# Router phase: the per-row shift of the graph-branch normalisation moved from the Vector engine to TensorE and PSUM, with ScalarE, GpSimd and Vector handshakes rewired

A Trainium2 kernel in raw Bass, reviewed for correctness before it was run.

## The reference

~~~python
import numpy as np
import jax
import jax.numpy as jnp
def _softmax(x, axis=-1):
    return jax.nn.softmax(x, axis=axis)
def _gelu(x):
    return jax.nn.gelu(x, approximate=True)
def _silu(x):
    return jax.nn.silu(x)
def _sigmoid(x):
    return jax.nn.sigmoid(x)
def _layernorm(x, axis=-1, eps=1e-05):
    m = jnp.mean(x, axis=axis, keepdims=True)
    v = jnp.var(x, axis=axis, keepdims=True)
    return (x - m) / jnp.sqrt(v + eps)
def _scatter_add(tgt, idx, src, axis=0):
    return tgt.at[idx].add(src)
def _segment_sum(src, seg, n):
    return jax.ops.segment_sum(src, seg, n)
kernel_name = 'mk_gps_d1_gnn_r8_a39a78'
def setup_inputs(seed: int=0):
    np.random.seed(seed)
    _w = jnp.asarray
    def _rec_inputs():
        import jax
        import jax.numpy as jnp
        _gk = jax.random.key(seed)
        x = -0.0003713 + 1 * jax.random.normal(jax.random.fold_in(_gk, 1), (6250, 256), jnp.float32)
        src = jax.random.randint(jax.random.fold_in(_gk, 2), (100000,), 0, 6250, jnp.int32)
        dst = jnp.minimum((6250 * jax.random.uniform(jax.random.fold_in(_gk, 3), (100000,)) ** 2.0).astype(jnp.int32), 49999)
        _o = jnp.argsort(dst, stable=True)
        src = src[_o]
        dst = dst[_o]
        return (x, src, dst)
    x, src, dst = _rec_inputs()
    def _L0_gnn_setup():
        import jax, jax.numpy as jnp
        import numpy as np
        N, E, IN, OUT = (6250, 100000, 256, 256)
        EPS = 1e-05
        key = jax.random.key(seed)
        k1, k2, k3 = jax.random.split(key, 3)
        x = jax.random.normal(k1, (N, IN), dtype=jnp.float32)
        edge_index = jax.random.randint(k2, (2, E), 0, N, dtype=jnp.int64)
        batch = jnp.zeros((N,), dtype=jnp.int64)
        scale = jnp.sqrt(2.0 / (IN + OUT)).astype(jnp.float32)
        W = jax.random.normal(k3, (IN, OUT), dtype=jnp.float32) * scale
        conv_bias = jnp.zeros((OUT,), dtype=jnp.float32)
        ln_weight = jnp.ones((OUT,), dtype=jnp.float32)
        ln_bias = jnp.zeros((OUT,), dtype=jnp.float32)
        prelu_a = jnp.full((1,), 0.25, dtype=jnp.float32)
        return {'x': x, 'edge_index': edge_index, 'batch': batch, 'W': W, 'conv_bias': conv_bias, 'ln_weight': ln_weight, 'ln_bias': ln_bias, 'prelu_a': prelu_a}
    _L0_gnn_all = _L0_gnn_setup()
    _L0_gnn_in = {k: v for k, v in _L0_gnn_all.items() if k in ('W', 'conv_bias', 'ln_weight', 'ln_bias', 'prelu_a')}
    del _L0_gnn_all
    def _L0_mix_setup():
        import jax, jax.numpy as jnp
        import numpy as np
        DIM = 256
        HEADS = 4
        DIM_HEAD = 32
        NUM_MEM = 4
        HIDDEN = HEADS * DIM_HEAD
        SCALE = DIM_HEAD ** (-0.5)
        def rmsnorm(x, g):
            n = jnp.linalg.norm(x, axis=-1, keepdims=True)
            return x / jnp.maximum(n, 1e-12) * g * x.shape[-1] ** 0.5
        key = jax.random.key(seed)
        ks = jax.random.split(key, 8)
        B, N = (4, 2048)
        return {'x': jax.random.normal(ks[0], (B, N, DIM), jnp.float32), 't': jax.random.normal(ks[1], (B,), jnp.float32), 'w_qkv': jax.random.normal(ks[2], (DIM, 3 * HIDDEN), jnp.float32) * 0.02, 'mem_kv': jax.random.normal(ks[3], (2, HEADS, DIM_HEAD, NUM_MEM), jnp.float32), 'w_out': jax.random.normal(ks[4], (HIDDEN, DIM), jnp.float32) * 0.02, 'b_out': jnp.zeros((DIM,), jnp.float32), 'g_out': jnp.ones((DIM,), jnp.float32), 'g_pre': jnp.ones((DIM,), jnp.float32)}
    _L0_mix_all = _L0_mix_setup()
    _L0_mix_in = {k: v for k, v in _L0_mix_all.items() if k in ('t', 'w_qkv', 'mem_kv', 'w_out', 'b_out', 'g_out', 'g_pre')}
    del _L0_mix_all
    def _L0_ffn_setup():
        import jax, jax.numpy as jnp
        import numpy as np
        E = 8
        K = 2
        D = 256
        H = 512
        DOUT = 256
        EPS = 1e-05
        key = jax.random.key(seed)
        ks = jax.random.split(key, 9)
        s = 0.02
        return {'x': jax.random.normal(ks[0], (4, 1024, D), jnp.float32), 'gamma': 1.0 + 0.05 * jax.random.normal(ks[1], (D,), jnp.float32), 'beta': 0.05 * jax.random.normal(ks[2], (D,), jnp.float32), 'Wr': 0.01 * jax.random.normal(ks[3], (D, E), jnp.float32), 'br': jnp.zeros((E,), jnp.float32), 'W1': s * jax.random.normal(ks[4], (E, D, H), jnp.float32), 'b1': s * jax.random.normal(ks[5], (E, H), jnp.float32), 'W2': s * jax.random.normal(ks[6], (E, H, DOUT), jnp.float32), 'b2': s * jax.random.normal(ks[7], (E, DOUT), jnp.float32)}
    _L0_ffn_all = _L0_ffn_setup()
    _L0_ffn_in = {k: v for k, v in _L0_ffn_all.items() if k in ('gamma', 'beta', 'Wr', 'br', 'W1', 'b1', 'W2', 'b2')}
    del _L0_ffn_all
    return {'x': x, 'src': src, 'dst': dst, 'L0_gnn_W': _L0_gnn_in['W'], 'L0_gnn_conv_bias': _L0_gnn_in['conv_bias'], 'L0_gnn_ln_weight': _L0_gnn_in['ln_weight'], 'L0_gnn_ln_bias': _L0_gnn_in['ln_bias'], 'L0_gnn_prelu_a': _L0_gnn_in['prelu_a'], 'L0_mix_t': _L0_mix_in['t'], 'L0_mix_w_qkv': _L0_mix_in['w_qkv'], 'L0_mix_mem_kv': _L0_mix_in['mem_kv'], 'L0_mix_w_out': _L0_mix_in['w_out'], 'L0_mix_b_out': _L0_mix_in['b_out'], 'L0_mix_g_out': _L0_mix_in['g_out'], 'L0_mix_g_pre': _L0_mix_in['g_pre'], 'L0_ffn_gamma': _L0_ffn_in['gamma'], 'L0_ffn_beta': _L0_ffn_in['beta'], 'L0_ffn_Wr': _L0_ffn_in['Wr'], 'L0_ffn_br': _L0_ffn_in['br'], 'L0_ffn_W1': _L0_ffn_in['W1'], 'L0_ffn_b1': _L0_ffn_in['b1'], 'L0_ffn_W2': _L0_ffn_in['W2'], 'L0_ffn_b2': _L0_ffn_in['b2']}
def reference(x, src, dst, L0_gnn_W, L0_gnn_conv_bias, L0_gnn_ln_weight, L0_gnn_ln_bias, L0_gnn_prelu_a, L0_mix_t, L0_mix_w_qkv, L0_mix_mem_kv, L0_mix_w_out, L0_mix_b_out, L0_mix_g_out, L0_mix_g_pre, L0_ffn_gamma, L0_ffn_beta, L0_ffn_Wr, L0_ffn_br, L0_ffn_W1, L0_ffn_b1, L0_ffn_W2, L0_ffn_b2):
    import jax
    import jax.numpy as jnp
    def _L0_gnn_ref(x, edge_index, batch, W, conv_bias, ln_weight, ln_bias, prelu_a):
        import jax, jax.numpy as jnp
        import numpy as np
        N, E, IN, OUT = (6250, 100000, 256, 256)
        EPS = 1e-05
        n = x.shape[0]
        src, dst = (edge_index[0], edge_index[1])
        loop = jnp.arange(n, dtype=src.dtype)
        src_f = jnp.concatenate([src, loop])
        dst_f = jnp.concatenate([dst, loop])
        h = x @ W
        deg = jax.ops.segment_sum(jnp.ones_like(dst_f, dtype=h.dtype), dst_f, num_segments=n)
        dinv = jax.lax.rsqrt(deg)
        norm = dinv[src_f] * dinv[dst_f]
        out = jax.ops.segment_sum(h[src_f] * norm[:, None], dst_f, num_segments=n) + conv_bias
        mu = out.mean()
        xc = out - mu
        std = jnp.sqrt((xc * xc).mean())
        y = xc / (std + EPS) * ln_weight + ln_bias
        return jnp.where(y >= 0, y, prelu_a * y)
    def _L0_mix_ref(x, t, w_qkv, mem_kv, w_out, b_out, g_out, g_pre):
        import jax, jax.numpy as jnp
        import numpy as np
        DIM = 256
        HEADS = 4
        DIM_HEAD = 32
        NUM_MEM = 4
        HIDDEN = HEADS * DIM_HEAD
        SCALE = DIM_HEAD ** (-0.5)
        def rmsnorm(x, g):
            n = jnp.linalg.norm(x, axis=-1, keepdims=True)
            return x / jnp.maximum(n, 1e-12) * g * x.shape[-1] ** 0.5
        b, n, c = x.shape
        xn = rmsnorm(x, g_pre)
        qkv = xn @ w_qkv
        q, k, v = jnp.split(qkv, 3, axis=-1)
        def to_heads(z):
            return z.reshape(b, n, HEADS, DIM_HEAD).transpose(0, 2, 3, 1)
        q, k, v = map(to_heads, (q, k, v))
        mk = jnp.broadcast_to(mem_kv[0], (b, HEADS, DIM_HEAD, NUM_MEM))
        mv = jnp.broadcast_to(mem_kv[1], (b, HEADS, DIM_HEAD, NUM_MEM))
        k = jnp.concatenate([mk, k], axis=-1)
        v = jnp.concatenate([mv, v], axis=-1)
        q = jax.nn.softmax(q, axis=-2) * SCALE
        k = jax.nn.softmax(k, axis=-1)
        context = jnp.einsum('bhdn,bhen->bhde', k, v)
        out = jnp.einsum('bhde,bhdn->bhen', context, q)
        out = out.transpose(0, 3, 1, 2).reshape(b, n, HIDDEN)
        out = rmsnorm(out @ w_out + b_out, g_out)
        return out + x
    def _L0_ffn_ref(x, gamma, beta, Wr, br, W1, b1, W2, b2):
        import jax, jax.numpy as jnp
        import numpy as np
        E = 8
        K = 2
        D = 256
        H = 512
        DOUT = 256
        EPS = 1e-05
        mu = jnp.mean(x, axis=-1, keepdims=True)
        var = jnp.mean(jnp.square(x - mu), axis=-1, keepdims=True)
        xn = (x - mu) * jax.lax.rsqrt(var + EPS) * gamma + beta
        logits = jnp.einsum('bsd,de->bse', xn, Wr) + br
        top_vals, top_idx = jax.lax.top_k(logits, K)
        w = jax.nn.softmax(top_vals, axis=-1)
        w_full = jnp.einsum('bsk,bske->bse', w, jax.nn.one_hot(top_idx, E, dtype=w.dtype))
        y = jnp.zeros(x.shape[:-1] + (DOUT,), x.dtype)
        for e in range(E):
            h = jax.nn.gelu(jnp.einsum('bsd,dh->bsh', xn, W1[e]) + b1[e], approximate=False)
            y_e = jnp.einsum('bsh,hd->bsd', h, W2[e]) + b2[e]
            y = y + y_e * w_full[..., e, None]
        return y
    edge_index = jnp.stack([src, dst])
    batch0 = jnp.zeros((6250,), jnp.int32)
    xn = _layernorm(x, axis=-1)
    x = x + _L0_gnn_ref(xn, edge_index, batch0, L0_gnn_W, L0_gnn_conv_bias, L0_gnn_ln_weight, L0_gnn_ln_bias, L0_gnn_prelu_a) + _L0_mix_ref(xn[None], L0_mix_t, L0_mix_w_qkv, L0_mix_mem_kv, L0_mix_w_out, L0_mix_b_out, L0_mix_g_out, L0_mix_g_pre)[0]
    x = x + _L0_ffn_ref(_layernorm(x, axis=-1)[None], L0_ffn_gamma, L0_ffn_beta, L0_ffn_Wr, L0_ffn_br, L0_ffn_W1, L0_ffn_b1, L0_ffn_W2, L0_ffn_b2)[0]
    return x
_drawn_inputs = setup_inputs
def setup_inputs(seed=0):
    import zlib
    import numpy as np
    out = dict(_drawn_inputs(seed))
    spreads = {'L0_gnn_conv_bias': (0.0, 0.1),
     'L0_gnn_ln_weight': (1.0, 0.2),
     'L0_gnn_ln_bias': (0.0, 0.1),
     'L0_mix_b_out': (0.0, 0.1),
     'L0_mix_g_out': (1.0, 0.2),
     'L0_mix_g_pre': (1.0, 0.6),
     'L0_ffn_br': (0.0, 0.384)}
    factors = {'L0_mix_w_qkv': 8.0,
     'L0_mix_mem_kv': 8.0,
     'L0_mix_w_out': 8.0,
     'L0_ffn_gamma': 8.0,
     'L0_ffn_beta': 8.0,
     'L0_ffn_Wr': 3.719,
     'L0_ffn_b1': 23.891,
     'L0_ffn_b2': 8.0}
    for name, (base, spread) in spreads.items():
        noise = np.random.default_rng([zlib.crc32(name.encode()), seed]).standard_normal(out[name].shape)
        drawn = base * np.exp(spread * noise) if base else spread * noise
        out[name] = jnp.asarray(drawn.astype(out[name].dtype))
    for name, factor in factors.items():
        out[name] = (out[name] * factor).astype(out[name].dtype)
    return out
~~~

## The kernel before

This version passed the check below.

Parts that the change does not touch are left out, as marked.

~~~python
import concourse.bass as bass
from concourse import mybir
from contextlib import ExitStack
f32, i32, bf16 = mybir.dt.float32, mybir.dt.int32, mybir.dt.bfloat16
ALU, ACT, AX = mybir.AluOpType, mybir.ActivationFunctionType, mybir.AxisListType
P = 128
N, E, D = 6250, 100000, 256
NX, HID, EPS = 8, 512, 1e-5
HEADS, DH, MEM = 4, 32, 4
KC = D // P
HC = HID // P
T = -(-N // P)
TAIL = N - (T - 1) * P
NP = T * P
GC = 4
GE = GC * P
NG = -(-E // GE)
GH = NG // 2
WIN = 96
NC = NG * GC
OHC = 14
OHB = NC // OHC
ACCW = (N // WIN + 1) * WIN + 16
assert ACCW >= N + WIN and NG == 2 * GH and NG == 4 * T and NC % (2 * OHC) == 0 and T % 4 == 1
PADNODE = 8191
SW = -(-N // WIN)
NTILE = (2 * N + NX * (P - 1)) // P
NSTEP = NTILE + 1
assert (NTILE - 1) % 4 == 0
IB = 7
NB = 7
assert 2 * T == 2 * NB * IB
ZS = 16
UN = 4
U = T // UN
KVW = 257
W1ROW = KC * HID + HC
def build(nc, a_x, a_src, a_dst, a_gw, a_cb, a_lnw, a_lnb, a_pre, a_wqkv, a_mk, a_mv, a_wout, a_bout,
          a_gout, a_gpre, a_gamma, a_beta, a_wr, a_br, a_w1, a_w2, a_b2, a_out):
    table = nc.dram_tensor("table", (N, D), f32, kind="Internal").ap()
    results = nc.dram_tensor("results", (2 * N + NTILE * P, D), f32, kind="Internal").ap()
    with ExitStack() as ctx:
        def sb(name, shape, dt=f32):
            return ctx.enter_context(nc.sbuf_tensor(name, shape, dt))
        def semaphore(phase, name):
            phase.append(nc.alloc_semaphore(name))
# ... lines 47 to 53 left out
        RG = sb("RG", [P, 4 * W1ROW])
# ... lines 55 to 113 left out
        ps = [ctx.enter_context(nc.psum_tensor(f"ps{i}", [P, 512], f32)) for i in range(8)]
# ... lines 115 to 146 left out
        FULL = GH * GE
        LASTG = E - (NG - 1) * GE
        phase = []
        with nc.Block() as block:
            pads = semaphore(phase, "p_pads")
            e_in = semaphore(phase, "p_edges_in")
            x_in = [semaphore(phase, f"p_x_in{k}") for k in range(7)]
            w_in = semaphore(phase, "p_weights_in")
            const = semaphore(phase, "p_const")
            dv = semaphore(phase, "p_dve_order")
            pl = semaphore(phase, "p_pool_order")
            rel_ok = semaphore(phase, "p_rel_ready")
            tr_ok = semaphore(phase, "p_transposed")
            tr_ev = semaphore(phase, "p_transposed_copied")
            bt_ok = semaphore(phase, "p_base_transposed")
            oh_ok = semaphore(phase, "p_onehots_ready")
            oh_free = semaphore(phase, "p_onehots_free")
            deg_ok = semaphore(phase, "p_deg_ready")
            root_in = semaphore(phase, "p_root_in")
            root_ok = semaphore(phase, "p_root_done")
            aff_ok = semaphore(phase, "p_affine_ready")
            z_ok = semaphore(phase, "p_z_ready")
            sum_ok = semaphore(phase, "p_sums")
            zt_ps = semaphore(phase, "p_zT_psum")
            zt_ok = semaphore(phase, "p_zT_copied")
            tw = [semaphore(phase, f"p_table{k}") for k in range(4)]
# ... lines 173 to 199 left out
            def _(act):
# ... lines 201 to 218 left out
                for n, dest in enumerate((dT, dstrel, srci)):
                    for h in range(2):
                        act.wait_ge(tr_ok, 2 * n + h + 1)
                        act.activation(dest[:, h * GH:(h + 1) * GH, :].rearrange("p g c -> p c g"),
                                       ps[2 * n + h][:, 0:GC * GH].rearrange("p (c g) -> p c g", c=GC),
                                       ACT.Copy).then_inc(tr_ev, 1)
                for k in range(7):
                    act.wait_ge(x_in[k], 16 * (2 if k == 6 else 1))
                def sums(t, u):
                    act.activation(slot[:, u, :], x_all[:, bass.ds(t, 1), :].rearrange("p a f -> p (a f)"),
                                   ACT.Copy, accum_out=total_x[:, bass.ds(t, 1)]).then_inc(sum_ok, 1)
                    act.wait_ge(sum_ok, t + 1)
                def squares(t, u):
# ... lines 232 to 238 left out
                sums(T - 1, 0)
                act.activation(negmean, total_x, ACT.Copy, scale=-1.0 / D).then_inc(sum_ok, 1)
                act.wait_ge(sum_ok, T + 1)
                with nc.scalar.Fori(0, U) as i:
# ... lines 243 to 248 left out
                def z_tiles(q, h, turn):
# ... lines 250 to 252 left out
                    for u in range(4):
                        act.activation(zslot[:, 4 * h + u, :],
                                       x_all[:, bass.ds(q * 4 + u, 1), :].rearrange("p a f -> p (a f)"),
                                       ACT.Identity, bias=zs_b[:, bass.ds(q * 4 + u, 1)],
                                       scale=zs_s[:, bass.ds(q * 4 + u, 1)]).then_inc(z_ok, 1)
                for h in range(4):
                    z_tiles(h, h, 0)
# ... lines 260 to 264 left out
                act.activation(zslot[:, 0, :], x_all[:, T - 1, :], ACT.Identity, bias=zs_b[:, T - 1:T],
                               scale=zs_s[:, T - 1:T]).then_inc(z_ok, 1)
            @block.gpsimd
            def _(pool):
# ... lines 269 to 304 left out
            def _(pe):
# ... lines 306 to 322 left out
                with nc.tensor.Fori(0, OHB // 2) as i:
                    for k in range(2):
# ... lines 325 to 328 left out
                        last.then_inc(oh_free, 1)
                nc.tensor.matmul(ps[7][:, 0:T], zeroB, zeroB[:, 0:T], start=False, stop=True).then_inc(deg_ok, 1)
                def flip(t, u):
                    pe.wait_ge(z_ok, t + 1)
                    pe.wait_ge(zt_ok, t + 1)
                    for k in range(KC):
                        last = nc.tensor.transpose(ps[u % 4][:, k * P:(k + 1) * P], zslot[:, u, k * P:(k + 1) * P],
                                                   ident[:, :])
                    last.then_inc(zt_ps, 1)
                with nc.tensor.Fori(0, T // ZS) as i:
# ... lines 339 to 439 left out
        TA, TC, TB, TD = (n * T for n in range(4))
        rs = cq
        negM = small[:, 1:2]
        mrow = slotb[:, 0, 0:P]
        emk = small[:, 4:4 + MEM]
        emT = sb("emT", [MEM, P])
        mvT = sb("mvT", [MEM, P + 1])
        cn = slotb[:, 0, P:2 * P]
        cnT = slotb[:, 1, 0:P]
        psA, psC, psT, psO = [ps[2], ps[3]], ps[4], ps[5], [ps[6], ps[7]]
        phase = []
        with nc.Block() as block:
            got = [semaphore(phase, f"a_rows{k}") for k in range(16)]
            idx_ok = semaphore(phase, "a_indices")
            turns = semaphore(phase, "a_turns")
            pe_done = semaphore(phase, "a_group_multiplied")
            s_ok = semaphore(phase, "a_onehots")
            acc_ok = semaphore(phase, "a_group_added")
            zt_ok = semaphore(phase, "a_z_copied")
            mm_ok = semaphore(phase, "a_products")
            kv_ev = semaphore(phase, "a_kv_copied")
            ks_ok = semaphore(phase, "a_keys_less_max")
            ex_ok = semaphore(phase, "a_keys_exp")
            cx_ok = semaphore(phase, "a_context_added")
            m_ps = semaphore(phase, "a_max_transposed")
            m_ok = semaphore(phase, "a_max_ready")
            mem_ok = semaphore(phase, "a_memory_exp")
            mid_pe = semaphore(phase, "a_setup_products")
            mid_dve = semaphore(phase, "a_setup_vector")
            q_ps = semaphore(phase, "a_q_psum")
            q_ev = semaphore(phase, "a_q_copied")
            q_sub = semaphore(phase, "a_q_less_max")
            q_exp = semaphore(phase, "a_q_exp")
            q_n = semaphore(phase, "a_q_normed")
            qt_ps = semaphore(phase, "a_qT_psum")
            qt_ok = semaphore(phase, "a_qT_copied")
            o_ps = semaphore(phase, "a_o_psum")
            o_ok = semaphore(phase, "a_o_ready")
            sq_ok = semaphore(phase, "a_o_squared")
            xs_in = [semaphore(phase, f"a_x{k}") for k in range(UN)]
            xb_ok = semaphore(phase, "a_x_plus_norm")
            on_ok = semaphore(phase, "a_attention_normed")
            res_ok = semaphore(phase, "a_residual_summed")
            root_in = semaphore(phase, "a_root_in")
            root_ok = semaphore(phase, "a_root_done")
            dv = semaphore(phase, "a_dve_order")
            @block.sync
            def _(sp):
                def x_tile(t, u, rows=P):
                    sp.wait_ge(res_ok, t + 1)
                    src_ = a_x[bass.ds(t * P, P), :] if rows == P else a_x[(T - 1) * P:N, :]
                    sp.dma_start(slot[0:rows, u, :], src_).then_inc(xs_in[u], 16)
                sp.wait_ge(q_ps, T)
                with nc.sync.Fori(0, U) as i:
# ... lines 494 to 497 left out
            def _(pool):
                flat = srci[:, 0:NG, :].rearrange("p g c -> p (g c)")
                def turn(first, half, count):
# ... lines 501 to 504 left out
                    for s in range(16):
                        if s % 4 == 0 and s:
                            pool.wait_ge(pe_done, first + (s // 4 + 1))
                            pool.sem_inc(turns, 1)
# ... lines 509 to 517 left out
            def _(pe):
# ... lines 519 to 533 left out
                def keys_values(t, u):
                    pe.wait_ge(zt_ok, t + 1)
                    pe.wait_ge(kv_ev, t + 1)
                    for k in range(KC):
                        last = nc.tensor.matmul(psA[u][:, 0:D], slot[:, u, k * P:(k + 1) * P], wqkv[:, k, P:3 * P],
                                                start=k == 0, stop=k == KC - 1)
                    last.then_inc(mm_ok, 1)
# ... lines 541 to 546 left out
                pe.wait_ge(ks_ok, 1)
                nc.tensor.transpose(psT[:, 0:P], cn, ident[:, :]).then_inc(mid_pe, 1)
                pe.wait_ge(mid_dve, 1)
                last = nc.tensor.matmul(psO[0][:, 0:P], ones[:, :], cn, start=True, stop=True)
                last.then_inc(mid_pe, 1)
                pe.wait_ge(mem_ok, 1)
                nc.tensor.transpose(psO[1][0:MEM, 0:P], emk, ident[:, :])
                nc.tensor.transpose(psO[1][0:MEM, P:2 * P], mvv[:, :], ident[:, :]).then_inc(mid_pe, 1)
                pe.wait_ge(mid_dve, 2)
                nc.tensor.matmul(psC[:, 0:P + 1], emT[:, :], mvT[:, :], start=True, stop=False,
                                 skip_group_check=True)
                def context(t, u):
                    pe.wait_ge(ex_ok, t + 3)
                    nc.tensor.matmul(psC[:, 0:P + 1], esl[:, u, 0:P],
                                     kv[:, bass.ds(t, 1), P:2 * P + 1].rearrange("p a f -> p (a f)"),
                                     start=False, stop=False, skip_group_check=True).then_inc(cx_ok, 1)
                aggregate(*group(0, (1, TC), 0))
                context(0, 0)
# ... lines 565 to 568 left out
                pe.wait_ge(mid_dve, 3)
                nc.tensor.transpose(psT[:, 0:P], cn, ident[:, :]).then_inc(mid_pe, 1)
                pe.wait_ge(mid_dve, 4)
                nc.tensor.matmul(psO[0][:, 0:D], cnT, wout[:, :], start=True, stop=True).then_inc(mid_pe, 1)
                def queries(t, u):
                    pe.wait_ge(zt_ok, t + (T + 1))
                    for k in range(KC):
                        last = nc.tensor.matmul(psA[u][:, 0:P], slot[:, u, k * P:(k + 1) * P], wqkv[:, k, 0:P],
                                                start=k == 0, stop=k == KC - 1)
                    last.then_inc(q_ps, 1)
                def flip(t, u):
                    pe.wait_ge(q_n, t + 1)
                    nc.tensor.transpose(psT[:, 0:P], ksl[:, u, :], ident[:, :]).then_inc(qt_ps, 1)
                def attend(t, u):
                    pe.wait_ge(qt_ok, t + 1)
                    pe.wait_ge(o_ok, t + 1)
                    nc.tensor.matmul(psO[u][:, 0:D], qtl[:, u, :], cw[:, :], start=True, stop=True).then_inc(o_ps, 1)
                def step(i, j, g):
                    t = j if i is None else i * UN + j
# ... lines 588 to 609 left out
            def _(act):
                act.sem_inc(kv_ev, 2)
                act.sem_inc(cx_ok, 2)
                def z_copy(t, u):
                    act.activation(slot[:, u, :].rearrange("p (k n) -> p k n", k=KC), zT[:, :, bass.ds(t * P, P)],
                                   ACT.Copy).then_inc(zt_ok, 1)
                def kv_out(t, u):
                    act.wait_ge(mm_ok, t + 1)
                    act.activation(kv[:, bass.ds(t, 1), 0:2 * P].rearrange("p a f -> p (a f)"), psA[u][:, 0:D],
                                   ACT.Copy, scale=cq[:, bass.ds(t, 1)]).then_inc(kv_ev, 1)
                z_copy(0, 0)
                with nc.scalar.Fori(0, U) as i:
# ... lines 622 to 635 left out
                def q_out(t, u):
                    act.wait_ge(q_ps, t + 1)
                    act.activation(qsl[:, u, :], psA[u][:, 0:P], ACT.Copy,
                                   scale=cq[:, bass.ds(t, 1)]).then_inc(q_ev, 1)
                def q_power(t, u):
                    act.wait_ge(q_sub, t + 1)
                    act.activation(qsl[:, u, :], qsl[:, u, :], ACT.Exp).then_inc(q_exp, 1)
                def qt_out(t, u):
                    act.wait_ge(qt_ps, t + 1)
                    act.activation(qtl[:, u, :], psT[:, 0:P], ACT.Copy).then_inc(qt_ok, 1)
                def square(t, u):
                    act.wait_ge(o_ok, t + 3)
                    act.activation(slotb[:, u, :], o_all[:, bass.ds(t, 1), :].rearrange("p a f -> p (a f)"),
                                   ACT.Square, accum_out=ssq[:, bass.ds(t, 1)]).then_inc(sq_ok, 1)
                    act.wait_ge(sq_ok, t + 1)
# ... lines 651 to 674 left out
                def x_plus_norm(t, u, turn):
                    act.wait_ge(xs_in[u], turn * 16 + 16)
                    act.activation(slot[:, u, :], slot[:, u, :], ACT.Identity, scale=x1s[:, bass.ds(t, 1)],
                                   bias=x1b[:, bass.ds(t, 1)]).then_inc(xb_ok, 1)
                with nc.scalar.Fori(0, U) as i:
# ... lines 680 to 683 left out
            def _(v):
# ... lines 685 to 726 left out
                v.sem_inc(m_ok, 1)
                ch.done(nc.vector.tensor_scalar(cn, ident[:, :], small[:, 0:1], None, ALU.mult))
                v.sem_inc(mid_dve, 1)
                v.wait_ge(mid_pe, 2)
# ... lines 731 to 772 left out
                LINKS = 3
# ... lines 774 to 799 left out
                def residual(t, u):
                    row = o_all[:, bass.ds(t, 1), :].rearrange("p a f -> p (a f)")
                    nc.vector.scalar_tensor_tensor(row, row, rs[:, bass.ds(t, 1)], gout[:, :], ALU.mult,
                                                   ALU.mult).then_inc(on_ok, 1)
                    v.wait_ge(xb_ok, t + 1)
                    v.wait_ge(on_ok, t + 1)
                    nc.vector.tensor_tensor(row, row, slot[:, u, :], ALU.add).then_inc(res_ok, 1)
                with nc.vector.Fori(0, U) as i:
                    for u in range(UN):
# ... lines 809 to 812 left out
        with nc.Block() as block:
            rows_in = [semaphore(phase, f"s_rows{k}") for k in range(GC)]
            idx_ok = semaphore(phase, "s_indices")
            turns = semaphore(phase, "s_turns")
            hot_ok = semaphore(phase, "s_onehots")
            prod_ok = semaphore(phase, "s_products")
            sum_ok = semaphore(phase, "s_added")
            dv = semaphore(phase, "s_dve_order")
# ... lines 821 to 876 left out
        over(phase)
        aw, bw, a1 = gw[:, 0, :], gw[:, 1, :], small[:, 20:21]
        tot2 = small[:, 24:26]
        phase = []
        with nc.Block() as block:
            at_ok = semaphore(phase, "c_tile_copied")
            pr_ok = semaphore(phase, "c_products")
            y_ok = semaphore(phase, "c_rows_ready")
            root_in = semaphore(phase, "c_root_in")
            root_ok = semaphore(phase, "c_root_done")
            dv = semaphore(phase, "c_dve_order")
            part = semaphore(phase, "c_partial_sums")
            whole = semaphore(phase, "c_total_sums")
            @block.scalar
            def _(act):
                def tile(t, u):
                    act.wait_ge(pr_ok, t + 1)
                    act.activation(slot[:, u, :].rearrange("p (k n) -> p k n", k=KC), acc[:, :, bass.ds(t * P, P)],
                                   ACT.Copy).then_inc(at_ok, 1)
                with nc.scalar.Fori(0, U) as i:
                    for u in range(UN):
# ... lines 898 to 902 left out
            def _(pe):
                pe.sem_inc(pr_ok, 4)
                def tile(t, u):
                    pe.wait_ge(at_ok, t + 1)
                    pe.wait_ge(y_ok, t + 1)
                    for k in range(KC):
                        last = nc.tensor.matmul(ps[u][:, 0:D], slot[:, u, k * P:(k + 1) * P], gw[:, k, :],
                                                start=k == 0, stop=k == KC - 1)
                    last.then_inc(pr_ok, 1)
# ... lines 912 to 915 left out
                for n in range(2):
                    pe.wait_ge(part, n + 1)
                    nc.tensor.matmul(ps[4][:, n:n + 1], ones[:, :], small[:, 24 + n:25 + n], start=True,
                                     stop=True).then_inc(whole, 1)
            @block.vector
            def _(v):
                v.sem_inc(y_ok, 4)
                ch = Chain(v, dv)
                def rows(t, u):
                    v.wait_ge(pr_ok, t + 5)
                    nc.vector.scalar_tensor_tensor(y_all[:, bass.ds(t, 1), :].rearrange("p a f -> p (a f)"),
                                                   ps[u][:, 0:D], dinv[:, bass.ds(t, 1)], cbias[:, :],
                                                   ALU.mult, ALU.add).then_inc(y_ok, 1)
                def row_stats(t):
                    v.wait_ge(y_ok, t + 5)
                    return nc.vector.bn_stats(stats[:, bass.ds(t, 1), :].rearrange("p a f -> p (a f)"),
                                              y_all[:, bass.ds(t, 1), :].rearrange("p a f -> p (a f)"))
                rows(0, 0)
                with nc.vector.Fori(0, U) as i:
# ... lines 935 to 969 left out
                ch.done(nc.vector.tensor_scalar(aw, lnw[:, :], d2, None, ALU.mult))
                ch.done(nc.vector.tensor_scalar(bw, aw, mu, None, ALU.mult))
                ch.done(nc.vector.tensor_tensor(bw, lnb[:, :], bw, ALU.subtract))
                ch.done(nc.vector.tensor_scalar(a1, pre[:, :], -1.0, 1.0, ALU.mult, ALU.add))
        over(phase)
# ... lines 975 to 990 left out
        dump = flat[:, 640:640 + NTILE]
        posf, hif, lof = (rt[:, 500 + 100 * k:500 + 100 * k + 2 * T] for k in range(3))
        pos_i, part_i = (rt[:, 800 + 100 * k:800 + 100 * k + 2 * T].bitcast(i32) for k in range(2))
        pad = rt[:, 1000:1000 + NTILE]
        held = rt[:, 1110:1110 + NTILE]
        held_i = rt[:, 1220:1220 + NTILE].bitcast(i32)
        lo1 = [R2[:, n * IB * P:(n + 1) * IB * P].rearrange("p (c j) -> p c j", c=IB) for n in range(NB)]
        hi1 = [R2[:, NB * IB * P + n * IB * NTILE:NB * IB * P + (n + 1) * IB * NTILE]
               .rearrange("p (c j) -> p c j", c=IB) for n in range(NB)]
        uT = [grows[:, 4 + k, :] for k in range(2)]
        zero_c = grows[:, 6, 0:P]
        phase = []
        with nc.Block() as block:
            w2_in = semaphore(phase, "r_w2_in")
            y1 = semaphore(phase, "r_scaled")
            y2 = semaphore(phase, "r_shifted")
            ng_ok = semaphore(phase, "r_negative_part")
            xa_ok = semaphore(phase, "r_residual_added")
            x_ok = semaphore(phase, "r_x1_ready")
            st_ok = semaphore(phase, "r_stats")
            root_in = semaphore(phase, "r_root_in")
            root_ok = semaphore(phase, "r_root_done")
            dv = semaphore(phase, "r_dve_order")
            aff = semaphore(phase, "r_affine")
            n_ok = semaphore(phase, "r_n_ready")
            keep = [semaphore(phase, f"r_n_kept{k}") for k in range(4)]
            f_ps = semaphore(phase, "r_nT_psum")
            f_ok = semaphore(phase, "r_nT_ready")
            l_ps = semaphore(phase, "r_logits_psum")
            l_ok = semaphore(phase, "r_logits")
            ex_in = semaphore(phase, "r_exp_in")
            ex_ok = semaphore(phase, "r_exp_done")
            hot = semaphore(phase, "r_choices")
            rank = semaphore(phase, "r_ranks_psum")
            placed = semaphore(phase, "r_places")
            pl = semaphore(phase, "r_pool_order")
            tags = semaphore(phase, "r_tags")
            pl_hot = semaphore(phase, "r_place_onehots")
            pl_tag = [semaphore(phase, f"r_place_onehots_tagged{k}") for k in range(NB)]
            pl_free = semaphore(phase, "r_place_onehots_free")
            inv_ok = semaphore(phase, "r_inverse_psum")
            @block.sync
            def _(sp):
                sp.dma_start(R3[:, 0:room], a_w2).then_inc(w2_in, 16)
                def keep_tile(t, u):
                    sp.wait_ge(n_ok, t + 1)
                    sp.dma_start(table[bass.ds(t * P, P), :], slot[:, u, :]).then_inc(keep[u], 16)
                with nc.sync.Fori(0, U) as i:
                    for u in range(UN):
                        keep_tile(i * UN + u, u)
                sp.wait_ge(n_ok, T)
                sp.dma_start(table[(T - 1) * P:N, :], slot[0:TAIL, 0, :]).then_inc(keep[0], 16)
                for u in range(UN):
                    sp.wait_ge(keep[u], 16 * (U + (1 if u == 0 else 0)))
                sp.wait_ge(w2_in, 16)
            @block.scalar
            def _(act):
                def negative(t, u):
                    act.wait_ge(y2, t + 1)
                    act.activation(slotb[:, u % 2, :], slot[:, 2 + u % 2, :], ACT.Relu, scale=-1.0).then_inc(ng_ok, 1)
                with nc.scalar.Fori(0, U) as i:
                    for u in range(UN):
                        negative(i * UN + u, u)
                negative(T - 1, 0)
                for n in range(2):
                    act.wait_ge(root_in, n + 1)
                    act.activation(sa[:, :], sc[:, :], ACT.Sqrt).then_inc(root_ok, 1)
                act.wait_ge(aff, 1)
                def norm(t, u, turn):
                    if not (isinstance(turn, int) and turn == 0):
                        act.wait_ge(keep[u], turn * 16)
                        act.wait_ge(f_ps, t - 3)
                    act.activation(slot[:, u, :], o_all[:, bass.ds(t, 1), :].rearrange("p a f -> p (a f)"),
                                   ACT.Identity, scale=zs_s[:, bass.ds(t, 1)],
                                   bias=zs_b[:, bass.ds(t, 1)]).then_inc(n_ok, 1)
                for u in range(UN):
# ... lines 1067 to 1069 left out
                        norm(i * UN + u, u, i)
                norm(T - 1, 0, U)
                act.wait_ge(ex_in, 1)
                act.activation(w2c[:, :], sec, ACT.Exp).then_inc(ex_ok, 1)
                act.wait_ge(tags, 2)
                with nc.scalar.Fori(0, 2) as i:
                    for n in range(1, NB, 2):
                        act.wait_ge(pl_hot, i * NB + (n + 1))
                        for c in range(IB):
                            last = act.activation(hi1[n][:, c, :], hi1[n][:, c, :], ACT.Copy,
                                                  scale=tag[:, bass.ds(i * (NB * IB) + (n * IB + c), 1)])
                        last.then_inc(pl_tag[n], 1)
            @block.gpsimd
            def _(pool):
                def residual(t, u):
                    pool.wait_ge(y2, t + 1)
                    row = o_all[:, bass.ds(t, 1), :].rearrange("p a f -> p (a f)")
                    nc.gpsimd.tensor_tensor(row, row, slot[:, 2 + u % 2, :], ALU.add).then_inc(xa_ok, 1)
                with nc.gpsimd.Fori(0, U) as i:
                    for u in range(UN):
                        residual(i * UN + u, u)
                residual(T - 1, 0)
                nc.gpsimd.iota(tag_i, pattern=[[2 * P, T], [1, 2]], base=1, channel_multiplier=2).then_inc(pl, 1)
                nc.gpsimd.iota(dump_i, pattern=[[P, NTILE]], base=2 * N + 1, channel_multiplier=1).then_inc(pl, 1)
                pool.wait_ge(pl, 2)
                nc.gpsimd.tensor_copy(tag, tag_i).then_inc(tags, 1)
                nc.gpsimd.tensor_copy(dump, dump_i).then_inc(tags, 1)
                pool.wait_ge(tags, 2)
                with nc.gpsimd.Fori(0, 2) as i:
                    for n in range(0, NB, 2):
                        pool.wait_ge(pl_hot, i * NB + (n + 1))
                        nc.gpsimd.tensor_tensor(hi1[n], hi1[n], tag[:, bass.ds((i * NB + n) * IB, IB)].unsqueeze(2)
                                                .to_broadcast([P, IB, NTILE]), ALU.mult).then_inc(pl_tag[n], 1)
            @block.tensor
            def _(pe):
                def flip(t, u):
                    pe.wait_ge(n_ok, t + 1)
                    pe.wait_ge(f_ok, t + 1)
                    for k in range(KC):
                        last = nc.tensor.transpose(ps[u % 2][:, k * P:(k + 1) * P], slot[:, u, k * P:(k + 1) * P],
                                                   ident[:, :])
                    last.then_inc(f_ps, 1)
                def logits(t, u):
                    pe.wait_ge(f_ok, t + 3)
                    pe.wait_ge(l_ok, t + 1)
                    for k in range(KC):
                        last = nc.tensor.matmul(ps[2 + u % 2][:, 0:NX], uT[u % 2][:, k * P:(k + 1) * P], wr[:, k, :],
                                                start=k == 0, stop=k == KC - 1)
                    last.then_inc(l_ps, 1)
                flip(0, 0)
                with nc.tensor.Fori(0, U) as i:
# ... lines 1121 to 1124 left out
                pe.wait_ge(hot, 1)
                nc.tensor.matmul(ps[4][:, 0:T * NX], tri[:, :], MM.rearrange("p t e -> p (t e)"), start=True, stop=True)
                nc.tensor.matmul(ps[5][:, 0:T * NX], ones[:, :], MM.rearrange("p t e -> p (t e)"), start=True,
                                 stop=True).then_inc(rank, 1)
                pe.sem_inc(pl_free, NB)
                nc.tensor.matmul(ps[6][:, 0:NTILE], zero_c, zero_c[:, 0:NTILE], start=True, stop=False)
                with nc.tensor.Fori(0, 2) as i:
                    for n in range(NB):
                        pe.wait_ge(pl_tag[n], i + 1)
                        for c in range(IB):
                            last = nc.tensor.matmul(ps[6][:, 0:NTILE], lo1[n][:, c, :], hi1[n][:, c, :],
                                                    start=False, stop=False)
                        last.then_inc(pl_free, 1)
                nc.tensor.matmul(ps[6][:, 0:NTILE], zero_c, zero_c[:, 0:NTILE], start=False,
                                 stop=True).then_inc(inv_ok, 1)
            @block.vector
            def _(v):
                nc.vector.memset(zero_c, 0.0)
                v.sem_inc(x_ok, 2)
                v.sem_inc(f_ok, 2)
                v.sem_inc(l_ok, 2)
                def scale(t):
                    row = y_all[:, bass.ds(t, 1), :].rearrange("p a f -> p (a f)")
                    nc.vector.tensor_tensor(row, row, aw, ALU.mult).then_inc(y1, 1)
                def shift(t, u):
                    v.wait_ge(y1, t + 1)
                    if not (isinstance(t, int) and t < 2):
                        v.wait_ge(xa_ok, t - 1)
                    nc.vector.tensor_tensor(slot[:, 2 + u, :], y_all[:, bass.ds(t, 1), :].rearrange("p a f -> p (a f)"),
                                            bw, ALU.add).then_inc(y2, 1)
                def finish(t, u):
                    v.wait_ge(ng_ok, t + 1)
                    v.wait_ge(xa_ok, t + 1)
                    row = o_all[:, bass.ds(t, 1), :].rearrange("p a f -> p (a f)")
                    nc.vector.scalar_tensor_tensor(row, slotb[:, u, :], a1, row, ALU.mult, ALU.add).then_inc(x_ok, 1)
                def row_stats(t):
                    v.wait_ge(x_ok, t + 3)
                    nc.vector.bn_stats(stats[:, bass.ds(t, 1), :].rearrange("p a f -> p (a f)"),
                                       o_all[:, bass.ds(t, 1), :].rearrange("p a f -> p (a f)")).then_inc(st_ok, 1)
                def step(t, j):
                    if j < T - 3:
                        scale(t + 3)
                    if 0 <= j:
                        row_stats(t)
                    if -2 <= j < T - 2:
                        shift(t + 2, j % 2)
                    if -1 <= j < T - 1:
                        finish(t + 1, (j + 1) % 2)
                for t in range(-3, UN):
                    step(t, t)
                with nc.vector.Fori(1, U - 1) as i:
                    for u in range(UN):
                        step(i * UN + u, UN + u)
                for t in range(T - 1 - UN, T):
                    step(t, t)
                v.wait_ge(st_ok, T)
                ch = Chain(v, dv)
                for t in range(T):
                    last = nc.vector.bn_aggr(mv[:, t, :], stats[:, t, :])
                ch.done(last)
                mean, var = mv[:, :, 0], mv[:, :, 1]
# ... lines 1186 to 1309 left out
        with nc.Block() as block:
            b2_in = semaphore(phase, "e_b2_in")
            x_in = [semaphore(phase, f"e_x{k}") for k in range(4)]
            w_in = [semaphore(phase, f"e_w{k}") for k in range(4)]
            xt_ps = semaphore(phase, "e_xT_psum")
            u_ok = semaphore(phase, "e_xT_ready")
            h_ps = semaphore(phase, "e_h_psum")
            h_ok = semaphore(phase, "e_gelu")
            y_ps = semaphore(phase, "e_y_psum")
            y_ok = semaphore(phase, "e_y_ready")
            y_out = [semaphore(phase, f"e_y_stored{k}") for k in range(4)]
            idx_ok = semaphore(phase, "e_indices")
            turns = semaphore(phase, "e_turns")
            psX, psH, psY = [ps[0], ps[1]], [ps[2], ps[3]], [ps[4], ps[5]]
            LOOPS = (NTILE - 1) // 4
# ... lines 1325 to 1340 left out
            def _(pe):
                pe.sem_inc(u_ok, 2)
                pe.sem_inc(y_ps, 2)
                def flip(t, s, turn):
                    pe.wait_ge(x_in[s], turn * 16 + 16)
                    pe.wait_ge(u_ok, t + 1)
                    for k in range(KC):
                        last = nc.tensor.transpose(psX[s % 2][:, k * P:(k + 1) * P], xr[:, s, k * P:(k + 1) * P],
                                                   ident[:, :])
                    last.then_inc(xt_ps, 1)
                def hidden(t, s, turn):
# ... lines 1352 to 1393 left out
            def _(v):
# ... lines 1395 to 1401 left out
                def bias(t, s, turn):
                    e = nc.vector.value_load(eid_i[0:1, bass.ds(t, 1)], min_val=0, max_val=NX - 1)
                    v.wait_ge(y_ps, t + 3)
                    if not (isinstance(turn, int) and turn == 0):
                        v.wait_ge(y_out[s], turn * 16)
                    nc.vector.tensor_tensor(yr[:, s, :], psY[s % 2][:, 0:D],
# ... lines 1408 to 1456 left out
        RS = 8
# ... lines 1458 to 1460 left out
        with nc.Block() as block:
            got = [semaphore(phase, f"o_rows{k}") for k in range(RS)]
            mid = semaphore(phase, "o_first_added")
            ok = semaphore(phase, "o_ready")
            stored = [semaphore(phase, f"o_stored{k}") for k in range(RS)]
# ... lines 1466 to 1479 left out
            def _(v):
                def combine(t, s, turn, n=P):
                    v.wait_ge(got[s], turn * 16 + 16)
                    x1 = o_all[0:n, bass.ds(t, 1), :].rearrange("p a f -> p (a f)")
                    nc.vector.scalar_tensor_tensor(slotb[0:n, s % 2, :], pairs[0:n, s, 0:D], w1c[0:n, bass.ds(t, 1)],
                                                   x1, ALU.mult, ALU.add).then_inc(mid, 1)
                    v.wait_ge(mid, t + 1)
                    nc.vector.scalar_tensor_tensor(pairs[0:n, s, 0:D], pairs[0:n, s, D:2 * D],
                                                   w2c[0:n, bass.ds(t, 1)], slotb[0:n, s % 2, :], ALU.mult,
                                                   ALU.add).then_inc(ok, 1)
                with nc.vector.Fori(0, T // RS) as i:
# ... lines 1491 to 1503 left out
def kernel(x, src, dst, L0_gnn_W, L0_gnn_conv_bias, L0_gnn_ln_weight, L0_gnn_ln_bias, L0_gnn_prelu_a, L0_mix_t,
# ... lines 1505 to 1521 left out
    }
    nc = bacc.Bacc("TRN2", target_bir_lowering=False, num_devices=1)
    arrays, args = {}, []
    for name, a in ins.items():
        a = np.ascontiguousarray(a)
        arrays[f"in_{name}"] = a
        args.append(nc.dram_tensor(f"in_{name}", a.shape, mybir.dt.from_np(a.dtype), kind="ExternalInput").ap())
    out = nc.dram_tensor("out", (N, D), f32, kind="ExternalOutput").ap()
# ... lines 1530 to 1533 left out
~~~

## The change

The change takes one of the Vector engine's per-tile passes off its queue. TensorE forms `y*aw + bw` in PSUM, using a one-row product of `ones` and `bw` plus an identity product of the scaled row, rotating over four banks. ScalarE then copies the sum to `slot` for GpSimd's residual add and writes the negative part to `slotb` for the PReLU correction. A new semaphore `y3` marks the SBUF copy, while `y2` now marks the PSUM result.

~~~diff
--- before.py
+++ after.py
@@ -1002,9 +1002,10 @@
         phase = []
         with nc.Block() as block:
             w2_in = semaphore(phase, "r_w2_in")
             y1 = semaphore(phase, "r_scaled")
-            y2 = semaphore(phase, "r_shifted")
+            y2 = semaphore(phase, "r_shifted_psum")
+            y3 = semaphore(phase, "r_shifted")
             ng_ok = semaphore(phase, "r_negative_part")
             xa_ok = semaphore(phase, "r_residual_added")
             x_ok = semaphore(phase, "r_x1_ready")
             st_ok = semaphore(phase, "r_stats")
@@ -1046,10 +1047,15 @@
             @block.scalar
             def _(act):
                 def negative(t, u):
                     act.wait_ge(y2, t + 1)
-                    act.activation(slotb[:, u % 2, :], slot[:, 2 + u % 2, :], ACT.Relu, scale=-1.0).then_inc(ng_ok, 1)
-                with nc.scalar.Fori(0, U) as i:
+                    if not (isinstance(t, int) and t < UN):
+                        act.wait_ge(xa_ok, t - 3)
+                    act.activation(slot[:, u, :], ps[u][:, 0:D], ACT.Copy).then_inc(y3, 1)
+                    act.activation(slotb[:, u % 2, :], ps[u][:, 0:D], ACT.Relu, scale=-1.0).then_inc(ng_ok, 1)
+                for u in range(UN):
+                    negative(u, u)
+                with nc.scalar.Fori(1, U) as i:
                     for u in range(UN):
                         negative(i * UN + u, u)
                 negative(T - 1, 0)
                 for n in range(2):
@@ -1081,11 +1087,11 @@
                         last.then_inc(pl_tag[n], 1)
             @block.gpsimd
             def _(pool):
                 def residual(t, u):
-                    pool.wait_ge(y2, t + 1)
+                    pool.wait_ge(y3, t + 1)
                     row = o_all[:, bass.ds(t, 1), :].rearrange("p a f -> p (a f)")
-                    nc.gpsimd.tensor_tensor(row, row, slot[:, 2 + u % 2, :], ALU.add).then_inc(xa_ok, 1)
+                    nc.gpsimd.tensor_tensor(row, row, slot[:, u, :], ALU.add).then_inc(xa_ok, 1)
                 with nc.gpsimd.Fori(0, U) as i:
                     for u in range(UN):
                         residual(i * UN + u, u)
                 residual(T - 1, 0)
@@ -1101,8 +1107,22 @@
                         nc.gpsimd.tensor_tensor(hi1[n], hi1[n], tag[:, bass.ds((i * NB + n) * IB, IB)].unsqueeze(2)
                                                 .to_broadcast([P, IB, NTILE]), ALU.mult).then_inc(pl_tag[n], 1)
             @block.tensor
             def _(pe):
+                def shift(t, u):
+                    pe.wait_ge(y1, t + 1)
+                    if not (isinstance(t, int) and t < UN):
+                        pe.wait_ge(ng_ok, t - 3)
+                    nc.tensor.matmul(ps[u][:, 0:D], ones[0:1, :], bw[0:1, :], start=True, stop=False)
+                    nc.tensor.matmul(ps[u][:, 0:D], ident[:, :],
+                                     y_all[:, bass.ds(t, 1), :].rearrange("p a f -> p (a f)"), start=False,
+                                     stop=True).then_inc(y2, 1)
+                for u in range(UN):
+                    shift(u, u)
+                with nc.tensor.Fori(1, U) as i:
+                    for u in range(UN):
+                        shift(i * UN + u, u)
+                shift(T - 1, 0)
                 def flip(t, u):
                     pe.wait_ge(n_ok, t + 1)
                     pe.wait_ge(f_ok, t + 1)
                     for k in range(KC):
@@ -1145,14 +1165,8 @@
                 v.sem_inc(l_ok, 2)
                 def scale(t):
                     row = y_all[:, bass.ds(t, 1), :].rearrange("p a f -> p (a f)")
                     nc.vector.tensor_tensor(row, row, aw, ALU.mult).then_inc(y1, 1)
-                def shift(t, u):
-                    v.wait_ge(y1, t + 1)
-                    if not (isinstance(t, int) and t < 2):
-                        v.wait_ge(xa_ok, t - 1)
-                    nc.vector.tensor_tensor(slot[:, 2 + u, :], y_all[:, bass.ds(t, 1), :].rearrange("p a f -> p (a f)"),
-                                            bw, ALU.add).then_inc(y2, 1)
                 def finish(t, u):
                     v.wait_ge(ng_ok, t + 1)
                     v.wait_ge(xa_ok, t + 1)
                     row = o_all[:, bass.ds(t, 1), :].rearrange("p a f -> p (a f)")
@@ -1165,10 +1179,8 @@
                     if j < T - 3:
                         scale(t + 3)
                     if 0 <= j:
                         row_stats(t)
-                    if -2 <= j < T - 2:
-                        shift(t + 2, j % 2)
                     if -1 <= j < T - 1:
                         finish(t + 1, (j + 1) % 2)
                 for t in range(-3, UN):
                     step(t, t)
~~~

## The check

The check is the build for the chip, then a run in the instruction-level simulator with its race detector on. The run must end, and the outputs must be finite and agree with the reference within bounds. The ways it can end:

A. it passes
B. a data race: two accesses to the same memory (SBUF, PSUM or DRAM) that nothing orders, a PSUM bank conflict among them
C. a semaphore race: a wait that different increments can meet, or an increment or clear that is not ordered with a wait and can change what the wait sees
D. deadlock or hang: instructions wait on each other for ever, whether the build finds the cycle, the simulator stops, or the run times out
E. NaN or inf turns up in an output or on the way
F. wrong values: finite, but they differ from the reference by more than the check allows
G. a read of memory that was never written or still holds another tile's data, or an access out of bounds
H. the build refuses the kernel: no space, an operand or instruction that the hardware rules do not allow, or a check of the builder such as low-precision accumulation
I. the chip stops the program with an error

## The review, before the run

Numbers used: T = 49, UN = 4, U = 12. Tiles 0..3 are unrolled, `Fori(1, U)` covers 4..47, and tile 48 is the tail.

**Counts.** `scale` increments `y1` 49 times: steps -3..3 give tiles 0..6, the loop gives 7..46, and steps 44 and 45 give 47 and 48. PE `shift`, ACT `negative` and Pool `residual` each run 49 times. They raise `y2`, `y3` and `ng_ok`, and `xa_ok`, to 49. Every wait is reachable. `finish(0)` comes after `scale(2)` and needs only `y1 >= 1` upstream, so there is no cycle.

**PSUM `ps[u]`.** PE writes and ACT reads twice after `act.wait_ge(y2, t + 1)`. Reuse waits for `pe.wait_ge(ng_ok, t - 3)`. For t = 4 that is `ng_ok >= 1`, the Relu of tile 0, and the Copy precedes it on the same in-order engine. Tile 48 uses bank 0 and waits for 45, which is tile 44. This is safe. The later `flip` and `logits` use of banks 0..3 follows `n_ok`, which ACT raises after all `negative` calls.

**`slot[:, u, :]`.** ACT writes and Pool reads after `y3 >= t + 1`. Reuse waits for `xa_ok >= t - 3`, which is the residual of tile t-4 in the same slot. This is safe. `norm` reuses `slot` only after `aff`, which depends on all `finish` calls.

**`y_all` and `o_all`.** PE reads the scaled row after `y1`. Pool adds into the `o_all` row, then Vector waits for `xa_ok >= t + 1`. Both are ordered.

**Matmul.** The K=1 product with `start=True` covers all 128 partitions and 256 columns, then the identity product accumulates. There is one group per bank, and 256 fp32 columns fit in a bank. The phase needs one more semaphore, within the 256 on the core, of which some are reserved. The value is `aw*y + bw` provided `bw` is the same in every partition, as its use as a broadcast row implies. No unwritten memory is read.

**`slotb[:, u % 2, :]`: the place deserving least trust.** It still has two buffers. ACT's Relu writes it in `negative(t)`, and Vector's `finish(t)` reads it as `slotb[:, u, :]`. The write-to-read direction is covered by `v.wait_ge(ng_ok, t + 1)`. For the reverse direction, `negative(t+2)` must follow `finish(t)`.

Before the change that order came from Vector's program order. Step t-1 issued `finish(t)` and step t issued `shift(t+2)`, whose `y2` increment released `negative(t+2)`. With `shift` on PE, `y2` no longer carries that fact.

What now precedes `negative(t+2)`:
- `y2 >= t+3` leads to PE `shift(t+2)`, which needs `y1 >= t+3`, that is `scale(t+2)`. Step t-1 issues `scale(t+2)`, then `row_stats(t-1)`, then `finish(t)`. So `scale(t+2)` comes before `finish(t)`, and only `finish(t-1)` is implied.
- `ng_ok >= t-1` on PE speaks only of ACT's own earlier work.
- `xa_ok >= t-1` on ACT speaks only of Pool's `residual(t-2)`, and Pool never waits for Vector's `finish`.

The first instance is t = 0. `negative(2)` writes `slotb[:, 0, :]` after `scale(2)` and `shift(2)`, with no `xa_ok` wait because 2 < UN. `finish(0)` reads the same bytes after `xa_ok >= 1`, and nothing orders the two. The pattern repeats through the loop. `finish(t)` also waits for GpSimd's add, so ACT can overtake it.

An `act.wait_ge(x_ok, t + 1)` before the Relu would close this: `x_ok` starts at 2, so it would mean `finish(t-2)` is done. Four `slotb` buffers without such a wait would leave order to `y1` alone. That would suffice, since `scale(t+4)` follows `finish(t)`, but the code keeps `u % 2`.

The race detector should report the ACT write against the Vector read before any value comparison matters.

A 4%, B 89%, C 1%, D 1%, E 0.5%, F 2.5%, G 0.5%, H 1%, I 0.5%.

Forecast: B

## The result

The version failed with a data race.

~~~text
RaceCondition: Single-core race (core 0)
WRITE(slotb) without proper synchronization with prior op READ(slotb) which is DVE instruction #1215, but this WRITE is only synchronized with DVE instructions through #1214.
Prior Instruction I-4752 : DVE TensorScalarPtr wait:S[r_residual_added]>=1 out=[dt.float32@R1_set:[[12593, 128], [1, 256]]] in=[dt.float32@slotb_set:[[512, 128], [1, 256]], dt.float32@small_set+20:[[64, 128], [1, 1]], dt.float32@R1_set:[[12593, 128], [1, 256]]] op0=AluOpType.mult reverse0=False op1=AluOpType.add reverse1=False apply_transpose=False is_tensor_scalar_addr=False is_scalar_tensor_tensor=True is_tensor_tensor_scan=False negate_second_output=False  update:S[r_x1_ready]++1
Current Instruction I-4094 : ACT Activation out=[dt.float32@slotb_set:[[512, 128], [1, 256]]] in=[dt.float32@ps2_set:[[512, 128], [1, 256]], 0, -1, 0] func=ActivationFunctionType.Relu  update:S[r_negative_part]++1
~~~

## The repair

A later version passed the same check. Against the failing version:

~~~diff
--- before.py
+++ after.py
@@ -1045,18 +1045,19 @@
                     sp.wait_ge(keep[u], 16 * (U + (1 if u == 0 else 0)))
                 sp.wait_ge(w2_in, 16)
             @block.scalar
             def _(act):
                 def negative(t, u):
                     act.wait_ge(y2, t + 1)
                     if not (isinstance(t, int) and t < UN):
                         act.wait_ge(xa_ok, t - 3)
                     act.activation(slot[:, u, :], ps[u][:, 0:D], ACT.Copy).then_inc(y3, 1)
+                    act.wait_ge(x_ok, t + 1)
                     act.activation(slotb[:, u % 2, :], ps[u][:, 0:D], ACT.Relu, scale=-1.0).then_inc(ng_ok, 1)
                 for u in range(UN):
                     negative(u, u)
                 with nc.scalar.Fori(1, U) as i:
                     for u in range(UN):
                         negative(i * UN + u, u)
                 negative(T - 1, 0)
                 for n in range(2):
                     act.wait_ge(root_in, n + 1)
~~~

## Why

**The fault.** `slotb[:, u % 2, :]` has two buffers. ScalarE's `negative(t)` writes one with `act.activation(slotb[:, u % 2, :], ps[u][:, 0:D], ACT.Relu, scale=-1.0)`. Vector's `finish(t)` reads it with `nc.vector.scalar_tensor_tensor(row, slotb[:, u, :], a1, row, ALU.mult, ALU.add)`. The read after the write is covered by `v.wait_ge(ng_ok, t + 1)`. The next write of the same buffer, in `negative(t+2)`, must come after `finish(t)`, and the changed version has nothing that says so.

**What ordered it before.** Vector's step t-1 issued `finish(t)`, and step t issued `shift(t+2)`. That shift raised `y2`, and `negative(t+2)` waited for `y2`. So the old `y2` carried two facts: that the shifted row was ready, and that Vector had passed `finish(t)`. With `shift` on TensorE the second fact is lost.

**What is left.** `negative(t+2)` waits for `y2 >= t+3`. That means TensorE's `shift(t+2)`, which waits for `y1 >= t+3`, that is Vector's `scale(t+2)`. Step t-1 calls `scale(t + 3)` for its own index first and `finish(t + 1)` last, so `scale(t+2)` comes before `finish(t)` in Vector's queue. ScalarE's other wait, `act.wait_ge(xa_ok, t - 3)`, gives only `residual(t-2)` on GpSimd. TensorE's `ng_ok` wait gives only earlier ScalarE work.

**The message.** The prior instruction waits for `S[r_residual_added]>=1`, reads `slotb` at offset 0 and `small_set+20`, which is `a1`, and updates `r_x1_ready`. That is `finish(0)`, in Vector's step -1. The current instruction reads `ps2_set` and writes `slotb` at offset 0. With u = 2, the first such call is `negative(2)`, in the unrolled head. In step -1 Vector issues `scale(2)` and then `finish(0)`, with no `row_stats` because j is negative. The chain through `y1` therefore ends just short of `finish(0)`. This fits "only synchronized with DVE instructions through #1214" against a read at #1215. The printed text does not say which instruction #1214 is.

The same gap exists by the code for each pair of tiles t and t+2. The tool names one pair.

**The repair.** The only added line is `act.wait_ge(x_ok, t + 1)`, before the Relu. `x_ok` starts at 2 through `v.sem_inc(x_ok, 2)`, and each `finish` adds 1. So `x_ok >= t + 1` means t - 1 finishes are done, the last being `finish(t-2)`, the previous reader of this buffer. For t = 2 the wait is for 3, which is `finish(0)`. For t = 0 and t = 1 the two initial increments satisfy it. The largest wait is 49 and `x_ok` reaches 51.

It adds no cycle. `finish(t-2)` needs `ng_ok` and `xa_ok` of tile t-2, and ScalarE has already issued its work for that tile.

This cures the fault: the writer now waits for the reader of the same bytes. The version passed the same check with no other change. The line stands after the Copy, so that Copy and its `y3` increment need not wait for `finish(t-2)`. All the other lines printed in the repair are context.

**Not settled.** No run shows whether the racing version would have given wrong values in the simulator, since the detector stopped it first. Giving `slotb` four buffers would also restore the order through `y1`, because `scale(t+4)` follows `finish(t)`. That is not run.

## On a chip

It could do harm on a chip: while Vector waits at `finish(t)` for GpSimd's add, ScalarE is free to put tile t+2's negative part into the buffer, and `finish(t)` would then add the wrong tile's values without an error, since its `ng_ok` wait is still met. This rests on the code and on the Trainium skill's page "Trainium Architecture — The Big Picture", which says that engines run in parallel and that unsynchronised access to the same memory is a real hazard. No chip run is shown, so how often it would happen is unknown.

## The review in hindsight

The review was right, down to the pair of instructions: it named `negative(2)` against `finish(0)` on `slotb[:, 0, :]`, and the tool reported exactly these. The step that decided it was to ask what `y2` had proved besides its own data, and then to place `scale(t+2)` and `finish(t)` in Vector's order: "So `scale(t+2)` comes before `finish(t)`, and only `finish(t-1)` is implied."

It also closed each other possible source of order, `ng_ok` on TensorE and `xa_ok` on ScalarE, by its count. The wait that it proposed is the line that the passing version adds. The shown evidence reveals no real flaw.

## What to carry to other kernels

When a producer moves to another engine, list what its semaphore proved through the old engine's program order, not only the data it announced. Any buffer whose reuse rested on that order needs another order that can be shown, such as a wait of its own. For each buffer with n copies, check the write of tile t+n against the read of tile t, and follow every semaphore chain back to a place in the reader's queue. A chain that ends one instruction before the read does not order that read.
